# A change to a kernel

A Trainium2 kernel in raw Bass. Each change is traced through the code before it is run; then its result is given, and at the end why.

## The inputs

From the reference program:

~~~python
kernel_name = 'mk_cond_resid_d2_seqx_r2_7e80f1'
_drawn_inputs = setup_inputs
def setup_inputs(seed: int=0):
    np.random.seed(seed)
    _w = jnp.asarray
    def _rec_inputs():
        import jax
        import jax.numpy as jnp
        _rk = jax.random.key(seed)
        x = -7.109e-05 + 0.9999 * jax.random.normal(jax.random.fold_in(_rk, 1), (64, 128, 2048), jnp.float32)
        _lenS = 128 - jax.random.randint(jax.random.fold_in(_rk, 7), (64,), 0, max(1, 128 // 4) + 1, jnp.int32)
        _lenS2 = 128 - jax.random.randint(jax.random.fold_in(_rk, 8), (64,), 0, max(1, 128 // 4) + 1, jnp.int32)
        itok_B_0_15 = jax.random.randint(jax.random.fold_in(_rk, 11), (64,), 0, 16, jnp.int32)
        itok_B_4_50 = jax.random.randint(jax.random.fold_in(_rk, 12), (64,), 4, 51, jnp.int32)
        return (x, itok_B_0_15, itok_B_4_50)
    x, itok_B_0_15, itok_B_4_50 = _rec_inputs()
    def _L0_cond_setup():
        import jax, jax.numpy as jnp
        import numpy as np
        NUM_CONDITIONS = 16
        IN_CH = 128
        OUT_CH = 128
        B = 64
        T = 2048
        key = jax.random.key(seed)
        k_x, k_w, k_c = jax.random.split(key, 3)
        x = jax.random.normal(k_x, (B, IN_CH, T), dtype=jnp.float32)
        bound = float(np.sqrt(6.0 / IN_CH))
        weights = jax.random.uniform(k_w, (NUM_CONDITIONS, IN_CH, OUT_CH), dtype=jnp.float32, minval=-bound, maxval=bound)
        condition = jax.random.randint(k_c, (B,), 0, NUM_CONDITIONS, dtype=jnp.int64)
        return {'x': x, 'weights': weights, 'condition': condition}
    _L0_cond_all = _L0_cond_setup()
    _L0_cond_in = {k: v for k, v in _L0_cond_all.items() if k in ('weights',)}
    del _L0_cond_all
    def _L1_cond_setup():
        import jax, jax.numpy as jnp
        import numpy as np
        RANK = 16
        ALPHA = 16.0
        SCALING = ALPHA / RANK
        key = jax.random.key(seed)
        k1, k2, k3, k4 = jax.random.split(key, 4)
        batch, n_tok, d_in, d_out, n_adapters, rank = (8, 1024, 2048, 2048, 64, RANK)
        x = jax.random.normal(k1, (batch, n_tok, d_in), dtype=jnp.float32)
        A = jax.random.normal(k2, (n_adapters, d_out, rank), dtype=jnp.float32) * 0.02
        B = jax.random.normal(k3, (n_adapters, rank, d_in), dtype=jnp.float32)
        adapter_ids = jax.random.randint(k4, (batch,), 0, n_adapters, dtype=jnp.int32)
        return {'x': x, 'A': A, 'B': B, 'adapter_ids': adapter_ids}
    _L1_cond_all = _L1_cond_setup()
    _L1_cond_in = {k: v for k, v in _L1_cond_all.items() if k in ('A', 'B')}
    del _L1_cond_all
    return {'x': x, 'itok_B_0_15': itok_B_0_15, 'itok_B_4_50': itok_B_4_50, 'L0_cond_weights': _L0_cond_in['weights'], 'L1_cond_A': _L1_cond_in['A'], 'L1_cond_B': _L1_cond_in['B']}
def setup_inputs(seed=0):
    import zlib
    import numpy as np
    out = dict(_drawn_inputs(seed))
    spreads = {}
    factors = {}
    for name, (base, spread) in spreads.items():
        noise = np.random.default_rng([zlib.crc32(name.encode()), seed]).standard_normal(out[name].shape)
        drawn = base * np.exp(spread * noise) if base else spread * noise
        out[name] = jnp.asarray(drawn.astype(out[name].dtype))
    for name, factor in factors.items():
        out[name] = (out[name] * factor).astype(out[name].dtype)
    return out
~~~

## The kernel

This version passes the check below.

~~~python
from contextlib import ExitStack
import concourse.bass as bass
from concourse import mybir
F32 = mybir.dt.float32
F32R = mybir.dt.float32r
I32 = mybir.dt.int32
ALU = mybir.AluOpType
P = 128
BATCHES, CHANNELS, TIME = 64, 128, 2048
CONDITIONS = 16
RANK = 16
HL = 2 * RANK
UNIT = 512
UNITS = TIME // UNIT
CHUNKS = UNIT // P
STRIDE = TIME // P
BODY = 4
TURNS = BATCHES // BODY
SLOTS = BODY * UNITS
AHEAD = 2
BEHIND = UNITS
B_FOLD = TIME // 256
A_PARTS = 4
A_CHUNKS = STRIDE // A_PARTS
def live(count):
    return not (isinstance(count, int) and count <= 0)
def cond_lora_residual(nc, x, cond_ids, adapter_ids, weights, lora_a, lora_b, out):
    a_dram = lora_a.rearrange("n (p j) r -> n p (j r)", j=STRIDE)
    b_dram = lora_b.rearrange("n r (h f) -> n (r h) f", h=B_FOLD)
    with ExitStack() as ctx:
        def sbuf(name, shape, dtype=F32):
            return ctx.enter_context(nc.sbuf_tensor(name, shape, dtype))
        def psum(name):
            return ctx.enter_context(nc.psum_tensor(name, [P, UNIT], F32))
        def sem(name):
            return ctx.enter_context(nc.semaphore(name))
        ident = sbuf("ident", [P, P])
        ident_r = sbuf("ident_r", [P, P], F32R)
        halves_sum = sbuf("halves_sum", [P, RANK])
        m_all = sbuf("m_all", [P, CONDITIONS, P])
        ids = sbuf("ids", [1, 2, BATCHES], I32)
        x_in = [sbuf(f"x_in{k}", [P, TIME]) for k in range(BODY)]
        x_out = [sbuf(f"x_out{k}", [P, TIME]) for k in range(BODY)]
        a_raw = [sbuf(f"a_raw{k}", [P, STRIDE, RANK]) for k in range(BODY)]
        b_raw = [sbuf(f"b_raw{k}", [P, TIME // B_FOLD]) for k in range(BODY)]
        xt_hi = [sbuf(f"xt_hi{u}", [P, UNIT], F32R) for u in range(UNITS)]
        xt_lo = [sbuf(f"xt_lo{u}", [P, UNIT], F32R) for u in range(UNITS)]
        a_hl = [sbuf(f"a_hl{i}", [P, STRIDE, 2, 2, HL], F32R) for i in range(2)]
        at = [sbuf(f"at{i}", [P, TIME], F32R) for i in range(2)]
        bt = [sbuf(f"bt{i}", [P, UNITS * CHUNKS, HL], F32R) for i in range(2)]
        m_sel = [sbuf(f"m_sel{i}", [P, P]) for i in range(2)]
        y_t = sbuf("y_t", [P, P])
        y_rows = [sbuf(f"y_rows{i}", [P, P]) for i in range(2)]
        g = [sbuf(f"g{i}", [P, P], F32R) for i in range(2)]
        t_bank = [psum(f"t_bank{i}") for i in range(2)]
        f_bank = [psum(f"f_bank{i}") for i in range(2)]
        y_bank = [psum(f"y_bank{i}") for i in range(2)]
        a_bank = psum("a_bank")
        small = psum("small")
        e_ps = small[:, 0:RANK]
        g_ps = small[:, P:2 * P]
        b_ps = small[:, 2 * P:4 * P]
        ids_in = sem("ids_in")
        w_in = sem("w_in")
        x_loaded = [sem(f"x_loaded{k}") for k in range(BODY)]
        a_loaded = [sem(f"a_loaded{k}") for k in range(BODY)]
        b_loaded = [sem(f"b_loaded{k}") for k in range(BODY)]
        stored = [sem(f"stored{k}") for k in range(BODY)]
        zeroed = sem("zeroed")
        ident_made = sem("ident_made")
        consts_made = sem("consts_made")
        t_done = sem("t_done")
        hi_done = sem("hi_done")
        lo_done = sem("lo_done")
        y_done = sem("y_done")
        f_done = sem("f_done")
        evacuated = sem("evacuated")
        m_picked = sem("m_picked")
        y_copied = sem("y_copied")
        e_done = sem("e_done")
        rows_copied = sem("rows_copied")
        g_done = sem("g_done")
        g_rounded = sem("g_rounded")
        g_split = sem("g_split")
        a_rounded = sem("a_rounded")
        a_split = sem("a_split")
        b_turned = sem("b_turned")
        b_rounded = sem("b_rounded")
        b_split = sem("b_split")
        a_turned = sem("a_turned")
        at_copied = sem("at_copied")
        block = ctx.enter_context(nc.Block())
        @block.sync
        def _(sp):
            def load_x(q, k):
                sp.dma_start(x_in[k][:], x[BODY * q + k]).then_inc(x_loaded[k], 16)
            def load_a(q, k, adapter):
                sp.dma_start(a_raw[k][:].rearrange("p j r -> p (j r)"),
                             a_dram[adapter]).then_inc(a_loaded[k], 16)
            def load_b(q, k, adapter):
                sp.dma_start(b_raw[k][:], b_dram[adapter]).then_inc(b_loaded[k], 16)
            def adapter_of(batch):
                return sp.value_load(ids[0:1, 1, bass.ds(batch, 1)], min_val=0,
                                     max_val=lora_a.shape[0] - 1)
            sp.dma_start(ids[0:1, 0, :], cond_ids).then_inc(ids_in, 16)
            sp.dma_start(ids[0:1, 1, :], adapter_ids).then_inc(ids_in, 16)
            load_x(0, 0)
            sp.wait_ge(ids_in, 32)
            for k in range(BODY):
                adapter = adapter_of(k)
                load_b(0, k, adapter)
                load_a(0, k, adapter)
                if k == 0:
                    sp.dma_start(m_all[:], weights.rearrange("m c d -> c m d")).then_inc(w_in, 16)
                if 0 < k < BODY - 1:
                    load_x(0, k)
            def turn(q, last):
                for k in range(BODY):
                    b = BODY * q + k
                    if not last:
                        adapter = adapter_of(b + BODY)
                        sp.wait_ge(a_split, b + 1)
                        load_a(q + 1, k, adapter)
                        sp.wait_ge(b_turned, b + 1)
                        load_b(q + 1, k, adapter)
                    if not last or k == 0:
                        if live(UNITS * b):
                            sp.wait_ge(f_done, UNITS * b)
                        if k == 0:
                            load_x(q, BODY - 1)
                        else:
                            load_x(q + 1, k - 1)
                    if live(b):
                        sp.wait_ge(evacuated, UNITS * b)
                        sp.dma_start(out[b - 1], x_out[(k - 1) % BODY][:]).then_inc(stored[(k - 1) % BODY], 16)
            turn(0, False)
            with sp.Fori(1, TURNS - 1) as q:
                turn(q, False)
            turn(TURNS - 1, True)
            sp.wait_ge(evacuated, UNITS * BATCHES)
            sp.dma_start(out[BATCHES - 1], x_out[BODY - 1][:]).then_inc(stored[BODY - 1], 16)
            for k in range(BODY):
                sp.wait_ge(stored[k], 16 * TURNS)
        @block.gpsimd
        def _(pool):
            nc.gpsimd.memset(ident[:], 0.0).then_inc(zeroed, 1)
            pool.wait_ge(zeroed, 1)
            nc.gpsimd.affine_select(out=ident[:], in_=ident[:], compare_op=ALU.not_equal, fill=1.0, base=0,
                                    pattern=[[-1, P]], channel_multiplier=1).then_inc(ident_made, 1)
            def split_a(k, b):
                part = a_hl[k // 2 % 2][:, :, k % 2, :, :]
                hi, lo = part[:, :, :, 0:RANK], part[:, :, :, RANK:HL]
                both = a_raw[k][:].rearrange("p j (o r) -> p j o r", o=1).to_broadcast([P, STRIDE, 2, RANK])
                nc.gpsimd.tensor_copy(hi, both).then_inc(a_rounded, 1)
                pool.wait_ge(a_rounded, b + 1)
                nc.gpsimd.tensor_tensor(lo, both, hi, ALU.subtract).then_inc(a_split, 1)
            pool.wait_ge(ids_in, 32)
            for k in range(BODY - 1):
                pool.wait_ge(a_loaded[k], 16)
                split_a(k, k)
            pool.wait_ge(consts_made, 1)
            def turn(q, last):
                for k in range(BODY):
                    b = BODY * q + k
                    if live(UNITS * (b - 1)):
                        pool.wait_ge(f_done, UNITS * (b - 1))
                    ka, qa = (k + 3) % BODY, q + (k + 3) // BODY
                    if not last or k == 0:
                        pool.wait_ge(a_loaded[ka], 16 * (qa + 1))
                        done = 2 * b + 2 if k % 2 else 2 * b
                        if live(done):
                            pool.wait_ge(a_turned, done)
                    cond = pool.value_load(ids[0:1, 0, bass.ds(b, 1)], min_val=0, max_val=CONDITIONS - 1)
                    nc.gpsimd.tensor_copy(m_sel[k % 2][:], m_all[:, cond, :]).then_inc(m_picked, 1)
                    if not last or k == 0:
                        split_a(ka, b + 3)
            turn(0, False)
            with pool.Fori(1, TURNS - 1) as q:
                turn(q, False)
            turn(TURNS - 1, True)
        @block.scalar
        def _(act):
            def round_unit(s, u):
                i = (u + AHEAD) % UNITS
                act.wait_ge(t_done, s + AHEAD + 1)
                if live(s + AHEAD + 1 - UNITS):
                    act.wait_ge(y_done, s + AHEAD + 1 - UNITS)
                nc.scalar.copy(xt_hi[i][:], t_bank[u % 2][:]).then_inc(hi_done, 1)
            def evacuate(k, u, count):
                act.wait_ge(f_done, count)
                nc.scalar.copy(x_out[k][:, UNIT * u:UNIT * (u + 1)], f_bank[u % 2][:]).then_inc(evacuated, 1)
            round_unit(-2, UNITS - 2)
            round_unit(-1, UNITS - 1)
            def turn(q, first, last):
                for k in range(BODY):
                    for u in range(UNITS):
                        s = SLOTS * q + UNITS * k + u
                        f = (UNITS * k + u - BEHIND - 1) % SLOTS
                        if not (first and UNITS * k + u < BEHIND + 1):
                            if f % UNITS == 0:
                                used = q if UNITS * k + u >= BEHIND + 1 else q - 1
                                if live(used):
                                    act.wait_ge(stored[f // UNITS], 16 * used)
                            evacuate(f // UNITS, f % UNITS, s - BEHIND)
                        if not (last and UNITS * k + u + AHEAD >= SLOTS):
                            round_unit(s, u)
            turn(0, True, False)
            with act.Fori(1, TURNS - 1) as q:
                turn(q, False, False)
            turn(TURNS - 1, False, True)
            for n in range(UNITS * BATCHES - BEHIND - 1, UNITS * BATCHES):
                if n % UNITS == 0:
                    act.wait_ge(stored[BODY - 1], 16 * (TURNS - 1))
                evacuate(n % SLOTS // UNITS, n % UNITS, n + 1)
        @block.vector
        def _(dve):
            def rest_of_unit(s, u):
                i = (u + AHEAD) % UNITS
                dve.wait_ge(hi_done, s + AHEAD + 1)
                nc.vector.tensor_tensor(xt_lo[i][:], t_bank[u % 2][:], xt_hi[i][:], ALU.subtract).then_inc(lo_done, 1)
            def split_b(k, b):
                part = bt[k % 2][:].rearrange("p (h f) c -> p h f c", h=B_FOLD)
                hi, lo = part[:, :, :, 0:RANK], part[:, :, :, RANK:HL]
                turned = b_ps.rearrange("p (f r h) -> p h f r", f=2, h=B_FOLD)
                dve.wait_ge(b_turned, b + 1)
                if live(UNITS * (b - 1)):
                    dve.wait_ge(y_done, UNITS * (b - 1))
                nc.vector.tensor_copy(hi, turned).then_inc(b_rounded, 1)
                dve.wait_ge(b_rounded, b + 1)
                nc.vector.tensor_tensor(lo, turned, hi, ALU.subtract).then_inc(b_split, 1)
            def copy_at(pair, part, count, used_units):
                dve.wait_ge(a_turned, count)
                if live(used_units):
                    dve.wait_ge(f_done, used_units)
                to = at[pair % 2][:].rearrange("m (p j) -> m p j", j=STRIDE)
                nc.vector.tensor_copy(to[:, :, A_CHUNKS * part:A_CHUNKS * (part + 1)],
                                      a_bank[:].rearrange("m (j p) -> m p j", p=P)).then_inc(at_copied, 1)
            def low_rank(k, b):
                i = (k - 1) % 2
                dve.wait_ge(y_done, UNITS * b)
                nc.vector.tensor_copy(y_t[0:HL, :], y_bank[i][0:HL, 0:P]).then_inc(y_copied, 1)
                dve.wait_ge(e_done, b)
                nc.vector.tensor_copy(y_rows[i][:, 4 * RANK * i:4 * RANK * (i + 1)].rearrange("c (n r) -> c n r", r=RANK),
                                      e_ps.rearrange("c (n r) -> c n r", n=1).to_broadcast([P, 4, RANK])).then_inc(rows_copied, 1)
                dve.wait_ge(g_done, b)
                if live(UNITS * (b - 2)):
                    dve.wait_ge(f_done, UNITS * (b - 2))
                nc.vector.tensor_copy(g[i][:], g_ps).then_inc(g_rounded, 1)
                dve.wait_ge(g_rounded, b)
                lo = slice(4 * RANK * i + HL, 4 * RANK * (i + 1))
                nc.vector.tensor_tensor(g[i][lo, :], g_ps[lo, :], g[i][lo, :], ALU.subtract).then_inc(g_split, 1)
            dve.wait_ge(ident_made, 1)
            nc.vector.tensor_copy(ident_r[:], ident[:]).then_inc(zeroed, 1)
            nc.vector.tensor_tensor(halves_sum[:], ident[:, 0:RANK], ident[:, RANK:HL], ALU.add).then_inc(zeroed, 1)
            nc.vector.memset(y_t[:], 0.0).then_inc(zeroed, 1)
            nc.vector.memset(y_rows[0][:], 0.0).then_inc(zeroed, 1)
            nc.vector.memset(y_rows[1][:], 0.0).then_inc(zeroed, 1)
            rest_of_unit(-2, UNITS - 2)
            split_b(0, 0)
            rest_of_unit(-1, UNITS - 1)
            dve.wait_ge(w_in, 16)
            nc.vector.tensor_tensor(m_all[:], m_all[:],
                                    ident[:].rearrange("p (m d) -> p m d", m=1).to_broadcast([P, CONDITIONS, P]),
                                    ALU.add).then_inc(consts_made, 1)
            copy_at(0, 0, 1, 0)
            copy_at(0, 1, 2, 0)
            dve.wait_ge(zeroed, 6)
            def turn(q, first, last):
                for k in range(BODY):
                    b = BODY * q + k
                    for u in range(UNITS):
                        s = SLOTS * q + UNITS * k + u
                        if u == 0 and not (first and k == 0):
                            low_rank(k, b)
                        if not (last and UNITS * k + u + AHEAD >= SLOTS):
                            rest_of_unit(s, u)
                        if u == 1 and not (last and k == BODY - 1):
                            split_b((k + 1) % BODY, b + 1)
                        if u in (0, 2) and not (last and k == BODY - 1):
                            part = u // 2 + (0 if k % 2 else 2)
                            pair = ((k + 1) // 2)
                            start = b + 1 if k % 2 else b
                            copy_at(pair, part, 2 * b + 2 + u // 2 + 1, UNITS * (start - 2))
            turn(0, True, False)
            with dve.Fori(1, TURNS - 1) as q:
                turn(q, False, False)
            turn(TURNS - 1, False, True)
            low_rank(0, BATCHES)
        @block.tensor
        def _(pe):
            def transpose_unit(s, position, turn_of_x):
                k, u = position // UNITS % BODY, position % UNITS
                if u == 0:
                    pe.wait_ge(x_loaded[k], 16 * (turn_of_x + 1))
                if live(s + AHEAD - 1):
                    pe.wait_ge(lo_done, s + AHEAD - 1)
                for c in range(CHUNKS):
                    col = UNIT * u + P * c
                    last = nc.tensor.transpose(t_bank[u % 2][:, P * c:P * (c + 1)], x_in[k][:, col:col + P], ident[:])
                last.then_inc(t_done, 1)
            def y_unit(k, u, s, b):
                pe.wait_ge(lo_done, s + 1)
                if u == 0:
                    pe.wait_ge(b_split, b + 1)
                for c in range(CHUNKS):
                    for half in (xt_hi, xt_lo):
                        last = nc.tensor.matmul(y_bank[k % 2][0:HL, 0:P], bt[k % 2][:, CHUNKS * u + c, :],
                                                half[u][:, P * c:P * (c + 1)],
                                                start=(u == 0 and c == 0 and half is xt_hi),
                                                stop=(u == UNITS - 1 and c == CHUNKS - 1 and half is xt_lo))
                last.then_inc(y_done, 1)
            def sum_halves(k, b):
                pe.wait_ge(y_copied, b)
                nc.tensor.matmul(e_ps, y_t[:], halves_sum[:], start=True, stop=True).then_inc(e_done, 1)
            def mix_low_rank(k, b):
                pe.wait_ge(rows_copied, b)
                nc.tensor.matmul(g_ps, y_rows[(k - 1) % 2][:], m_sel[(k - 1) % 2][:],
                                 start=True, stop=True).then_inc(g_done, 1)
            def mix_unit(k, u, s, b):
                if live(s - BEHIND - 1):
                    pe.wait_ge(evacuated, s - BEHIND - 1)
                if u == 0:
                    pe.wait_ge(m_picked, b)
                nc.tensor.matmul(f_bank[u % 2][:], m_sel[(k - 1) % 2][:],
                                 x_in[(k - 1) % BODY][:, UNIT * u:UNIT * (u + 1)], start=True, stop=False)
            def add_low_rank(k, u, b):
                if u == 0:
                    pe.wait_ge(g_split, b)
                    if k % 2:
                        pe.wait_ge(at_copied, 2 * b + 2)
                nc.tensor.matmul(f_bank[u % 2][:], g[(k - 1) % 2][:],
                                 at[(k - 1) % BODY // 2][:, UNIT * u:UNIT * (u + 1)],
                                 start=False, stop=True).then_inc(f_done, 1)
            def turn_b(k, b):
                for f in range(2):
                    last = nc.tensor.transpose(b_ps[:, P * f:P * (f + 1)], b_raw[k][:, P * f:P * (f + 1)], ident[:])
                last.then_inc(b_turned, 1)
            def turn_a(pair, part, before):
                if live(before):
                    pe.wait_ge(at_copied, before)
                for c in range(A_CHUNKS):
                    j = A_CHUNKS * part + c
                    rows = a_hl[pair % 2][:, j].rearrange("p b d c -> p (b d c)")
                    last = nc.tensor.matmul(a_bank[:, P * c:P * (c + 1)], rows, ident_r[:], start=True, stop=True)
                last.then_inc(a_turned, 1)
            pe.wait_ge(ident_made, 1)
            transpose_unit(-2, 0, 0)
            transpose_unit(-1, 1, 0)
            pe.wait_ge(b_loaded[0], 16)
            turn_b(0, 0)
            pe.wait_ge(zeroed, 6)
            pe.wait_ge(a_split, 2)
            turn_a(0, 0, 0)
            turn_a(0, 1, 1)
            def turn(q, first, last):
                for k in range(BODY):
                    b = BODY * q + k
                    for u in range(UNITS):
                        s = SLOTS * q + UNITS * k + u
                        position = UNITS * k + u + AHEAD
                        behind = not (first and k == 0)
                        if not (last and position >= SLOTS):
                            transpose_unit(s, position, q + position // SLOTS)
                        if u == 0 and behind:
                            sum_halves(k, b)
                        if behind:
                            mix_unit(k, u, s, b)
                        if u == 0 and behind:
                            mix_low_rank(k, b)
                        y_unit(k, u, s, b)
                        if u == 1 and not (last and k == BODY - 1):
                            kb, qb = (k + 1) % BODY, q + (k + 1) // BODY
                            pe.wait_ge(b_loaded[kb], 16 * (qb + 1))
                            turn_b(kb, b + 1)
                        if u in (0, 2) and not (last and k == BODY - 1):
                            if k % 2 and u == 0:
                                pe.wait_ge(a_split, b + 3)
                            turn_a((k + 1) // 2, u // 2 + (0 if k % 2 else 2), 2 * b + 2 + u // 2)
                        if behind:
                            add_low_rank(k, u, b)
            turn(0, True, False)
            with pe.Fori(1, TURNS - 1) as q:
                turn(q, False, False)
            turn(TURNS - 1, False, True)
            for u in range(UNITS):
                if u == 0:
                    sum_halves(0, BATCHES)
                mix_unit(0, u, UNITS * BATCHES + u, BATCHES)
                if u == 0:
                    mix_low_rank(0, BATCHES)
                add_low_rank(0, u, BATCHES)
_INS = ['x', 'itok_B_0_15', 'itok_B_4_50', 'L0_cond_weights', 'L1_cond_A', 'L1_cond_B']
def kernel(**inputs):
    import numpy as np
    import concourse.bacc as bacc
    from concourse.bass_utils import run_bass_kernel_spmd
    nc = bacc.Bacc("TRN2", target_bir_lowering=False, num_devices=1)
    arrays, args = {}, []
    for name in _INS:
        a = np.ascontiguousarray(inputs[name])
        if name.startswith("itok"):
            a = a.reshape(1, -1)
        arrays[f"in_{name}"] = a
        args.append(nc.dram_tensor(f"in_{name}", a.shape, mybir.dt.from_np(a.dtype), kind="ExternalInput").ap())
    out = nc.dram_tensor("out", (BATCHES, CHANNELS, TIME), F32, kind="ExternalOutput").ap()
    cond_lora_residual(nc, *args, out)
    result = run_bass_kernel_spmd(nc, [arrays], core_ids=[0])
    return result.results[0]["out"]
~~~

## The check

Each version is built for the chip and then run in the instruction-level simulator with its race detector on. The run must end, and the outputs must be finite and agree with the reference within bounds. A version can fail by a data race, a semaphore race, a deadlock, NaN or inf, wrong values, a read of memory that it has not written, or a refusal by the build. The simulator fills memory that was never written with NaN and refuses most reads of bytes that still belong to an earlier tile.

## Change 1, to the kernel above

~~~diff
--- before.py
+++ after.py
@@ -5,6 +5,7 @@
 F32R = mybir.dt.float32r
 I32 = mybir.dt.int32
 ALU = mybir.AluOpType
+AX = mybir.AxisListType
 P = 128
 BATCHES, CHANNELS, TIME = 64, 128, 2048
 CONDITIONS = 16
@@ -13,7 +14,8 @@
 UNIT = 512
 UNITS = TIME // UNIT
 CHUNKS = UNIT // P
-STRIDE = TIME // P
+BLOCK = 32
+STRIDE = TIME // BLOCK
 BODY = 4
 TURNS = BATCHES // BODY
 SLOTS = BODY * UNITS
@@ -21,7 +23,7 @@
 BEHIND = UNITS
 B_FOLD = TIME // 256
 A_PARTS = 4
-A_CHUNKS = STRIDE // A_PARTS
+A_BLOCKS = STRIDE // A_PARTS
 def live(count):
     return not (isinstance(count, int) and count <= 0)
 def cond_lora_residual(nc, x, cond_ids, adapter_ids, weights, lora_a, lora_b, out):
@@ -35,17 +37,16 @@
         def sem(name):
             return ctx.enter_context(nc.semaphore(name))
         ident = sbuf("ident", [P, P])
-        ident_r = sbuf("ident_r", [P, P], F32R)
-        halves_sum = sbuf("halves_sum", [P, RANK])
         m_all = sbuf("m_all", [P, CONDITIONS, P])
         ids = sbuf("ids", [1, 2, BATCHES], I32)
         x_in = [sbuf(f"x_in{k}", [P, TIME]) for k in range(BODY)]
         x_out = [sbuf(f"x_out{k}", [P, TIME]) for k in range(BODY)]
-        a_raw = [sbuf(f"a_raw{k}", [P, STRIDE, RANK]) for k in range(BODY)]
+        a_raw = [sbuf(f"a_raw{i}", [P, STRIDE, RANK]) for i in range(2)]
         b_raw = [sbuf(f"b_raw{k}", [P, TIME // B_FOLD]) for k in range(BODY)]
         xt_hi = [sbuf(f"xt_hi{u}", [P, UNIT], F32R) for u in range(UNITS)]
         xt_lo = [sbuf(f"xt_lo{u}", [P, UNIT], F32R) for u in range(UNITS)]
-        a_hl = [sbuf(f"a_hl{i}", [P, STRIDE, 2, 2, HL], F32R) for i in range(2)]
+        a_hl = [sbuf(f"a_hl{i}", [P, STRIDE, HL], F32R) for i in range(2)]
+        at_part = [sbuf(f"at_part{i}", [P, A_BLOCKS, BLOCK]) for i in range(2)]
         at = [sbuf(f"at{i}", [P, TIME], F32R) for i in range(2)]
         bt = [sbuf(f"bt{i}", [P, UNITS * CHUNKS, HL], F32R) for i in range(2)]
         m_sel = [sbuf(f"m_sel{i}", [P, P]) for i in range(2)]
@@ -55,17 +56,18 @@
         t_bank = [psum(f"t_bank{i}") for i in range(2)]
         f_bank = [psum(f"f_bank{i}") for i in range(2)]
         y_bank = [psum(f"y_bank{i}") for i in range(2)]
-        a_bank = psum("a_bank")
         small = psum("small")
-        e_ps = small[:, 0:RANK]
+        e_ps = small[:, 0:P]
         g_ps = small[:, P:2 * P]
-        b_ps = small[:, 2 * P:4 * P]
+        b_ps = psum("b_bank")[:, 0:2 * P]
         ids_in = sem("ids_in")
         w_in = sem("w_in")
+        x0_loaded = [sem(f"x0_loaded{u}") for u in range(UNITS)]
         x_loaded = [sem(f"x_loaded{k}") for k in range(BODY)]
-        a_loaded = [sem(f"a_loaded{k}") for k in range(BODY)]
+        a_loaded = [sem(f"a_loaded{i}") for i in range(2)]
         b_loaded = [sem(f"b_loaded{k}") for k in range(BODY)]
         stored = [sem(f"stored{k}") for k in range(BODY)]
+        ident_zeroed = sem("ident_zeroed")
         zeroed = sem("zeroed")
         ident_made = sem("ident_made")
         consts_made = sem("consts_made")
@@ -88,41 +90,51 @@
         b_rounded = sem("b_rounded")
         b_split = sem("b_split")
         a_turned = sem("a_turned")
-        at_copied = sem("at_copied")
+        at_made = sem("at_made")
         block = ctx.enter_context(nc.Block())
         @block.sync
         def _(sp):
             def load_x(q, k):
                 sp.dma_start(x_in[k][:], x[BODY * q + k]).then_inc(x_loaded[k], 16)
-            def load_a(q, k, adapter):
-                sp.dma_start(a_raw[k][:].rearrange("p j r -> p (j r)"),
-                             a_dram[adapter]).then_inc(a_loaded[k], 16)
-            def load_b(q, k, adapter):
+            def load_a(k, adapter):
+                for copy in range(2):
+                    at_partition = 2 * BLOCK * (k % 2) + BLOCK * copy
+                    sp.dma_start(a_raw[k // 2][at_partition:at_partition + BLOCK].rearrange("p j r -> p (j r)"),
+                                 a_dram[adapter]).then_inc(a_loaded[k // 2], 16)
+            def load_b(k, adapter):
                 sp.dma_start(b_raw[k][:], b_dram[adapter]).then_inc(b_loaded[k], 16)
             def adapter_of(batch):
                 return sp.value_load(ids[0:1, 1, bass.ds(batch, 1)], min_val=0,
                                      max_val=lora_a.shape[0] - 1)
             sp.dma_start(ids[0:1, 0, :], cond_ids).then_inc(ids_in, 16)
             sp.dma_start(ids[0:1, 1, :], adapter_ids).then_inc(ids_in, 16)
-            load_x(0, 0)
-            sp.wait_ge(ids_in, 32)
-            for k in range(BODY):
+            for u in range(UNITS):
+                sp.dma_start(x_in[0][:, UNIT * u:UNIT * (u + 1)],
+                             x[0, :, UNIT * u:UNIT * (u + 1)]).then_inc(x0_loaded[u], 16)
+                if u == 1:
+                    sp.wait_ge(ids_in, 32)
+                    adapter = adapter_of(0)
+                    load_b(0, adapter)
+            load_x(0, 1)
+            load_a(0, adapter)
+            adapter = adapter_of(1)
+            load_b(1, adapter)
+            load_a(1, adapter)
+            sp.dma_start(m_all[:], weights.rearrange("m c d -> c m d")).then_inc(w_in, 16)
+            load_x(0, 2)
+            for k in (2, 3):
                 adapter = adapter_of(k)
-                load_b(0, k, adapter)
-                load_a(0, k, adapter)
-                if k == 0:
-                    sp.dma_start(m_all[:], weights.rearrange("m c d -> c m d")).then_inc(w_in, 16)
-                if 0 < k < BODY - 1:
-                    load_x(0, k)
+                load_b(k, adapter)
+                load_a(k, adapter)
             def turn(q, last):
                 for k in range(BODY):
                     b = BODY * q + k
                     if not last:
                         adapter = adapter_of(b + BODY)
-                        sp.wait_ge(a_split, b + 1)
-                        load_a(q + 1, k, adapter)
+                        sp.wait_ge(a_split, b + 1 if k % 2 else b + 2)
+                        load_a(k, adapter)
                         sp.wait_ge(b_turned, b + 1)
-                        load_b(q + 1, k, adapter)
+                        load_b(k, adapter)
                     if not last or k == 0:
                         if live(UNITS * b):
                             sp.wait_ge(f_done, UNITS * b)
@@ -137,43 +149,44 @@
             with sp.Fori(1, TURNS - 1) as q:
                 turn(q, False)
             turn(TURNS - 1, True)
-            sp.wait_ge(evacuated, UNITS * BATCHES)
-            sp.dma_start(out[BATCHES - 1], x_out[BODY - 1][:]).then_inc(stored[BODY - 1], 16)
+            for u in range(UNITS):
+                sp.wait_ge(evacuated, UNITS * (BATCHES - 1) + u + 1)
+                sp.dma_start(out[BATCHES - 1, :, UNIT * u:UNIT * (u + 1)],
+                             x_out[BODY - 1][:, UNIT * u:UNIT * (u + 1)]).then_inc(stored[BODY - 1], 16)
             for k in range(BODY):
-                sp.wait_ge(stored[k], 16 * TURNS)
+                sp.wait_ge(stored[k], 16 * (TURNS if k < BODY - 1 else TURNS - 1 + UNITS))
         @block.gpsimd
         def _(pool):
-            nc.gpsimd.memset(ident[:], 0.0).then_inc(zeroed, 1)
-            pool.wait_ge(zeroed, 1)
+            nc.gpsimd.memset(ident[:], 0.0).then_inc(ident_zeroed, 1)
+            pool.wait_ge(ident_zeroed, 1)
             nc.gpsimd.affine_select(out=ident[:], in_=ident[:], compare_op=ALU.not_equal, fill=1.0, base=0,
                                     pattern=[[-1, P]], channel_multiplier=1).then_inc(ident_made, 1)
-            def split_a(k, b):
-                part = a_hl[k // 2 % 2][:, :, k % 2, :, :]
-                hi, lo = part[:, :, :, 0:RANK], part[:, :, :, RANK:HL]
-                both = a_raw[k][:].rearrange("p j (o r) -> p j o r", o=1).to_broadcast([P, STRIDE, 2, RANK])
-                nc.gpsimd.tensor_copy(hi, both).then_inc(a_rounded, 1)
-                pool.wait_ge(a_rounded, b + 1)
-                nc.gpsimd.tensor_tensor(lo, both, hi, ALU.subtract).then_inc(a_split, 1)
+            def split_a(k, n):
+                js = slice(STRIDE // 2 * (k % 2), STRIDE // 2 * (k % 2 + 1))
+                raw, part = a_raw[k // 2][:, js, :], a_hl[k // 2][:, js, :]
+                nc.gpsimd.tensor_copy(part[:, :, 0:RANK], raw).then_inc(a_rounded, 1)
+                pool.wait_ge(a_rounded, n + 1)
+                nc.gpsimd.tensor_tensor(part[:, :, RANK:HL], raw, part[:, :, 0:RANK], ALU.subtract).then_inc(a_split, 1)
+            pool.wait_ge(a_loaded[0], 64)
+            split_a(0, 0)
+            split_a(1, 1)
             pool.wait_ge(ids_in, 32)
-            for k in range(BODY - 1):
-                pool.wait_ge(a_loaded[k], 16)
-                split_a(k, k)
             pool.wait_ge(consts_made, 1)
             def turn(q, last):
                 for k in range(BODY):
                     b = BODY * q + k
                     if live(UNITS * (b - 1)):
                         pool.wait_ge(f_done, UNITS * (b - 1))
-                    ka, qa = (k + 3) % BODY, q + (k + 3) // BODY
-                    if not last or k == 0:
-                        pool.wait_ge(a_loaded[ka], 16 * (qa + 1))
-                        done = 2 * b + 2 if k % 2 else 2 * b
-                        if live(done):
-                            pool.wait_ge(a_turned, done)
+                    ka, qa = (k + 2) % BODY, q + (k + 2) // BODY
+                    more = not last or k < BODY - 2
+                    if more and k % 2 == 0:
+                        pool.wait_ge(a_loaded[ka // 2], 64 * (qa + 1))
+                        if live(2 * b):
+                            pool.wait_ge(a_turned, 2 * b)
                     cond = pool.value_load(ids[0:1, 0, bass.ds(b, 1)], min_val=0, max_val=CONDITIONS - 1)
                     nc.gpsimd.tensor_copy(m_sel[k % 2][:], m_all[:, cond, :]).then_inc(m_picked, 1)
-                    if not last or k == 0:
-                        split_a(ka, b + 3)
+                    if more:
+                        split_a(ka, b + 2)
             turn(0, False)
             with pool.Fori(1, TURNS - 1) as q:
                 turn(q, False)
@@ -189,10 +202,18 @@
             def evacuate(k, u, count):
                 act.wait_ge(f_done, count)
                 nc.scalar.copy(x_out[k][:, UNIT * u:UNIT * (u + 1)], f_bank[u % 2][:]).then_inc(evacuated, 1)
+            def place_at(k, part):
+                first = A_BLOCKS * (2 * (k % 2) + part)
+                to = at[k // 2][:].rearrange("m (p j) -> m j p", j=STRIDE)[:, first:first + A_BLOCKS, :]
+                nc.scalar.copy(to, at_part[part][:]).then_inc(at_made, 1)
             round_unit(-2, UNITS - 2)
             round_unit(-1, UNITS - 1)
+            for part in range(2):
+                act.wait_ge(a_turned, part + 1)
+                place_at(0, part)
             def turn(q, first, last):
                 for k in range(BODY):
+                    b = BODY * q + k
                     for u in range(UNITS):
                         s = SLOTS * q + UNITS * k + u
                         f = (UNITS * k + u - BEHIND - 1) % SLOTS
@@ -204,6 +225,11 @@
                             evacuate(f // UNITS, f % UNITS, s - BEHIND)
                         if not (last and UNITS * k + u + AHEAD >= SLOTS):
                             round_unit(s, u)
+                        if u in (1, 2) and not (last and k == BODY - 1):
+                            act.wait_ge(a_turned, 2 * b + 2 + u)
+                            if u == 1 and k % 2 and live(UNITS * (b - 1)):
+                                act.wait_ge(f_done, UNITS * (b - 1))
+                            place_at((k + 1) % BODY, u - 1)
             turn(0, True, False)
             with act.Fori(1, TURNS - 1) as q:
                 turn(q, False, False)
@@ -228,20 +254,17 @@
                 nc.vector.tensor_copy(hi, turned).then_inc(b_rounded, 1)
                 dve.wait_ge(b_rounded, b + 1)
                 nc.vector.tensor_tensor(lo, turned, hi, ALU.subtract).then_inc(b_split, 1)
-            def copy_at(pair, part, count, used_units):
-                dve.wait_ge(a_turned, count)
-                if live(used_units):
-                    dve.wait_ge(f_done, used_units)
-                to = at[pair % 2][:].rearrange("m (p j) -> m p j", j=STRIDE)
-                nc.vector.tensor_copy(to[:, :, A_CHUNKS * part:A_CHUNKS * (part + 1)],
-                                      a_bank[:].rearrange("m (j p) -> m p j", p=P)).then_inc(at_copied, 1)
+            def turn_a(k, part):
+                first = A_BLOCKS * (2 * (k % 2) + part)
+                nc.vector.transpose(at_part[part][:], a_hl[k // 2][:, first:first + A_BLOCKS, :].bitcast(F32)).then_inc(a_turned, 1)
             def low_rank(k, b):
                 i = (k - 1) % 2
                 dve.wait_ge(y_done, UNITS * b)
                 nc.vector.tensor_copy(y_t[0:HL, :], y_bank[i][0:HL, 0:P]).then_inc(y_copied, 1)
                 dve.wait_ge(e_done, b)
-                nc.vector.tensor_copy(y_rows[i][:, 4 * RANK * i:4 * RANK * (i + 1)].rearrange("c (n r) -> c n r", r=RANK),
-                                      e_ps.rearrange("c (n r) -> c n r", n=1).to_broadcast([P, 4, RANK])).then_inc(rows_copied, 1)
+                halves = e_ps[:, 0:HL].rearrange("c (n h r) -> c n r h", n=1, h=2).to_broadcast([P, 4, RANK, 2])
+                rows = y_rows[i][:, 4 * RANK * i:4 * RANK * (i + 1)].rearrange("c (n r) -> c n r", r=RANK)
+                nc.vector.tensor_reduce(rows, halves, AX.X, ALU.add).then_inc(rows_copied, 1)
                 dve.wait_ge(g_done, b)
                 if live(UNITS * (b - 2)):
                     dve.wait_ge(f_done, UNITS * (b - 2))
@@ -250,8 +273,6 @@
                 lo = slice(4 * RANK * i + HL, 4 * RANK * (i + 1))
                 nc.vector.tensor_tensor(g[i][lo, :], g_ps[lo, :], g[i][lo, :], ALU.subtract).then_inc(g_split, 1)
             dve.wait_ge(ident_made, 1)
-            nc.vector.tensor_copy(ident_r[:], ident[:]).then_inc(zeroed, 1)
-            nc.vector.tensor_tensor(halves_sum[:], ident[:, 0:RANK], ident[:, RANK:HL], ALU.add).then_inc(zeroed, 1)
             nc.vector.memset(y_t[:], 0.0).then_inc(zeroed, 1)
             nc.vector.memset(y_rows[0][:], 0.0).then_inc(zeroed, 1)
             nc.vector.memset(y_rows[1][:], 0.0).then_inc(zeroed, 1)
@@ -262,9 +283,10 @@
             nc.vector.tensor_tensor(m_all[:], m_all[:],
                                     ident[:].rearrange("p (m d) -> p m d", m=1).to_broadcast([P, CONDITIONS, P]),
                                     ALU.add).then_inc(consts_made, 1)
-            copy_at(0, 0, 1, 0)
-            copy_at(0, 1, 2, 0)
-            dve.wait_ge(zeroed, 6)
+            dve.wait_ge(a_split, 1)
+            turn_a(0, 0)
+            turn_a(0, 1)
+            dve.wait_ge(zeroed, 3)
             def turn(q, first, last):
                 for k in range(BODY):
                     b = BODY * q + k
@@ -274,13 +296,14 @@
                             low_rank(k, b)
                         if not (last and UNITS * k + u + AHEAD >= SLOTS):
                             rest_of_unit(s, u)
-                        if u == 1 and not (last and k == BODY - 1):
+                        if u == 0 and not (last and k == BODY - 1):
                             split_b((k + 1) % BODY, b + 1)
-                        if u in (0, 2) and not (last and k == BODY - 1):
-                            part = u // 2 + (0 if k % 2 else 2)
-                            pair = ((k + 1) // 2)
-                            start = b + 1 if k % 2 else b
-                            copy_at(pair, part, 2 * b + 2 + u // 2 + 1, UNITS * (start - 2))
+                        if u in (1, 2) and not (last and k == BODY - 1):
+                            if u == 1:
+                                dve.wait_ge(a_split, b + 2)
+                            if live(2 * b + u):
+                                dve.wait_ge(at_made, 2 * b + u)
+                            turn_a((k + 1) % BODY, u - 1)
             turn(0, True, False)
             with dve.Fori(1, TURNS - 1) as q:
                 turn(q, False, False)
@@ -290,8 +313,11 @@
         def _(pe):
             def transpose_unit(s, position, turn_of_x):
                 k, u = position // UNITS % BODY, position % UNITS
-                if u == 0:
-                    pe.wait_ge(x_loaded[k], 16 * (turn_of_x + 1))
+                loads = turn_of_x + 1 - (k == 0)
+                if not live(loads):
+                    pe.wait_ge(x0_loaded[u], 16)
+                elif u == 0:
+                    pe.wait_ge(x_loaded[k], 16 * loads)
                 if live(s + AHEAD - 1):
                     pe.wait_ge(lo_done, s + AHEAD - 1)
                 for c in range(CHUNKS):
@@ -311,7 +337,7 @@
                 last.then_inc(y_done, 1)
             def sum_halves(k, b):
                 pe.wait_ge(y_copied, b)
-                nc.tensor.matmul(e_ps, y_t[:], halves_sum[:], start=True, stop=True).then_inc(e_done, 1)
+                nc.tensor.transpose(e_ps, y_t[:], ident[:]).then_inc(e_done, 1)
             def mix_low_rank(k, b):
                 pe.wait_ge(rows_copied, b)
                 nc.tensor.matmul(g_ps, y_rows[(k - 1) % 2][:], m_sel[(k - 1) % 2][:],
@@ -327,7 +353,7 @@
                 if u == 0:
                     pe.wait_ge(g_split, b)
                     if k % 2:
-                        pe.wait_ge(at_copied, 2 * b + 2)
+                        pe.wait_ge(at_made, 2 * b + 2)
                 nc.tensor.matmul(f_bank[u % 2][:], g[(k - 1) % 2][:],
                                  at[(k - 1) % BODY // 2][:, UNIT * u:UNIT * (u + 1)],
                                  start=False, stop=True).then_inc(f_done, 1)
@@ -335,23 +361,12 @@
                 for f in range(2):
                     last = nc.tensor.transpose(b_ps[:, P * f:P * (f + 1)], b_raw[k][:, P * f:P * (f + 1)], ident[:])
                 last.then_inc(b_turned, 1)
-            def turn_a(pair, part, before):
-                if live(before):
-                    pe.wait_ge(at_copied, before)
-                for c in range(A_CHUNKS):
-                    j = A_CHUNKS * part + c
-                    rows = a_hl[pair % 2][:, j].rearrange("p b d c -> p (b d c)")
-                    last = nc.tensor.matmul(a_bank[:, P * c:P * (c + 1)], rows, ident_r[:], start=True, stop=True)
-                last.then_inc(a_turned, 1)
             pe.wait_ge(ident_made, 1)
             transpose_unit(-2, 0, 0)
             transpose_unit(-1, 1, 0)
             pe.wait_ge(b_loaded[0], 16)
             turn_b(0, 0)
-            pe.wait_ge(zeroed, 6)
-            pe.wait_ge(a_split, 2)
-            turn_a(0, 0, 0)
-            turn_a(0, 1, 1)
+            pe.wait_ge(zeroed, 3)
             def turn(q, first, last):
                 for k in range(BODY):
                     b = BODY * q + k
@@ -367,16 +382,14 @@
                             mix_unit(k, u, s, b)
                         if u == 0 and behind:
                             mix_low_rank(k, b)
+                        if u > 0 and behind:
+                            add_low_rank(k, u, b)
                         y_unit(k, u, s, b)
-                        if u == 1 and not (last and k == BODY - 1):
+                        if u == 0 and not (last and k == BODY - 1):
                             kb, qb = (k + 1) % BODY, q + (k + 1) // BODY
                             pe.wait_ge(b_loaded[kb], 16 * (qb + 1))
                             turn_b(kb, b + 1)
-                        if u in (0, 2) and not (last and k == BODY - 1):
-                            if k % 2 and u == 0:
-                                pe.wait_ge(a_split, b + 3)
-                            turn_a((k + 1) // 2, u // 2 + (0 if k % 2 else 2), 2 * b + 2 + u // 2)
-                        if behind:
+                        if u == 0 and behind:
                             add_low_rank(k, u, b)
             turn(0, True, False)
             with pe.Fori(1, TURNS - 1) as q:
~~~

### Trace

1. The diff, in order.
 - Constants: `STRIDE` becomes 64, `BLOCK` is 32, `A_BLOCKS` is 16; `AX` is added.
 - SBUF: `ident_r` and `halves_sum` go; `a_raw` is two pair slots; `a_hl` is [P,64,32]; `at_part` is new.
 - PSUM: `a_bank` goes, `e_ps` widens to 128 columns, `b_ps` moves to `b_bank`.
 - Semaphores: `x0_loaded`, `ident_zeroed` and `at_made` are new; `a_loaded` is per pair.
 - SP: split first x load, two A copies per batch, new prologue order, final store in four pieces.
 - Pool: `split_a` works on half of j over a pair.
 - ScalarE: `place_at`. VectorE: `turn_a` by transpose, `tensor_reduce`, earlier `split_b`.
 - PE: new first x waits, transpose in `sum_halves`, earlier `turn_b`, moved `add_low_rank`.

2. Does the A layout give the right product? `a_dram[adapter]` is [32, 1024], with time = 64p + j. Batch k fills partitions 64(k%2)+0..31 and +32..63 with the same rows. `a_hl` holds hi in columns 0..15 and lo in 16..31. VectorE transposes 32×32 blocks independently, as the Trainium skill's VectorE page states. Block j therefore becomes `at_part[m, j, p]`, with m over hi then lo in every quadrant. `place_at` writes it through "m (p j) -> m j p", so columns are 64p + j. The g rows of one batch are 32 of hi and 32 of `g - hi`, against two copies of (A hi, A lo). All four cross terms appear. Rows of the other batch meet zeros, from the zeroed half of `y_rows`, and finite `at` rows. The layout holds.

3. Can Pool read an unfilled `a_raw`? `split_a(0, 0)` reads all 128 partitions, so both batches are needed. Two batches times two DMAs give 64, and `pool.wait_ge(a_loaded[0], 64)` asks for all of it. Later, at b=2, ka=0 and the wait is 128; at b=60, ka=2 and it is 1024 = 64·16. SP reloads slot 0 at b=0 after `a_split` 2, at b=1 also 2, at b=4 after 6. Both half-splits have read the slot, and Pool has passed the previous count, so no later DMA can fill in a count.

4. Can `a_hl` be overwritten early? At even b Pool writes the pair b+2, b+3, whose slot last held b-2, b-1. Their four transposes bring `a_turned` to 2b, which is the wait. b=0 has a fresh slot; b=2 waits 4; b=60 waits 120. Odd b is behind the even wait on the same queue. VectorE at b waits `a_split` b+2, which is the split index b+1. The prologue needs only half 0, hence count 1.

5. `at_part` ping-pong: at b, u=1, VectorE refills part 0, last placed as number 2b+1, and waits `at_made` 2b+1. At u=2 it waits 2b+2. ScalarE waits `a_turned` 2b+3 and 2b+4. For b=0 these are 1, 2, 3, 4; for b=62 they are 125, 126, 127, 128. The counts match.

6. Is `at` free and complete? At odd b `place_at` starts the pair b+1 in the slot of b-3, b-2. It waits `f_done` 4(b-1), the end of batch b-2: b=3 waits 8, b=5 waits 16. At even b it finishes the current pair while PE reads the other slot. PE starts a pair at odd k with `at_made` 2b+2: at b=1 that is 4, all four parts.

7. First x loads: positions 0 to 3 with turn 0 give loads 0 and select `x0_loaded[0..3]`. Positions 16 in turn 0 give loads 1 and `x_loaded[0]` ≥ 16, the first plain load into slot 0. In the loop loads is an expression, `live` is true, and u>0 needs no wait. The mix of batch 0 comes after all four waits.

8. Low rank: `nc.tensor.transpose(e_ps, y_t[:], ident[:])` gives [c, m]. Columns 0..31 are hi ranks then lo ranks, and "c (n h r) -> c n r h" reduced over h adds r and r+16. Output is [P,4,16]. There is one PSUM input, with fp32 output in SBUF. `y_t` rows 32..127 are zeroed, and PE waits `zeroed` 3, matching three memsets. `ident_zeroed` now has its own count.

9. PSUM: two each of t, f and y banks, plus `small` and `b_bank`, make eight. Can `turn_b(b+1)` at u=0 overwrite data VectorE still reads? The preceding `y_unit` waited `b_split` b+1, so batch b's split is done. In `small`, `e_ps` is read before `rows_copied`, which PE awaits before writing `g_ps`; PE awaits `g_split` b before the next `e_ps`. Bank-level overlap is closed.

10. Does a cycle arise in steady b=5? PE transposes unit 22, VectorE finishes `low_rank`, and PE runs `y_unit`, `turn_b(6)`, then `add_low_rank`, which needs `g_split` 5 and `at_made` 12 from b=4. VectorE at u=0 needs `hi_done` 23 and `b_turned` 7, neither behind its later work. ScalarE at u=0 needs `f_done` 16; at u=1 it rounds before waiting for `a_turned` 13, while VectorE needs that rounding first. Pool's `a_split` 7 comes from b=4. SP stays loads ahead. In the prologue ScalarE rounds both units before waiting for `a_turned`, so VectorE reaches `turn_a`.

11. Moving `add_low_rank` for u>0 next to its mix keeps start then stop in `f_bank`. `evacuated` s-5 still frees that bank.

12. The end: `evacuated` 253..256 gate four stores; `stored[3]` reaches 240 + 64 = 304 = 16·19. ScalarE's wait for 240 comes before the writes that release them.

13. Operands: the VectorE transpose is SBUF to SBUF at 4 bytes, both sides fp32 by the `bitcast`. The Trainium skill does not say which dtypes or ranks that builder accepts, nor the positional order of `tensor_reduce`. ScalarE writes `at` as F32R, on values already rounded. SBUF use shrinks.

14. Forecast: no fault is found. The riskiest new access is ScalarE's rewrite of `at` while PE reads, closed by `act.wait_ge(f_done, UNITS * (b - 1))`. What remains is a build refusal over the new transpose or reduce forms.

Verdict before the run: it passes the check (chance of passing: 83 in 100).

### Result

The version passed the check.

## Why change 1 passed

A near version failed with a data race:

~~~text
PsumBankConflict: PSUM bank conflict (core 0): DVE READ(small) and the earlier PE WRITE(small) both use PSUM bank 6, partitions 0-31, and nothing orders them: the earlier instruction is PE instruction #77 and engine DVE is only synchronized with PE instructions through #67.
Prior Instruction I-1637 :  PE Matmult out=[dt.float32@small_set+384:[[512, 128], [1, 128]]] in=[dt.float32@ident_set:[[128, 128], [1, 128]], dt.float32@b_raw2_set+128:[[256, 128], [1, 128]]] start_tensor_calc=True stop_tensor_calc=True is_transpose=True tile_size=(128, 128) tile_position=(0, 0)  update:S[b_turned]++1
[cut]
~~~

From that version to this one:

~~~diff
--- before.py
+++ after.py
@@ -60,5 +60,5 @@
         e_ps = small[:, 0:P]
         g_ps = small[:, P:2 * P]
-        b_ps = small[:, 2 * P:4 * P]
+        b_ps = psum("b_bank")[:, 0:2 * P]
         ids_in = sem("ids_in")
         w_in = sem("w_in")
~~~

The weak place is the earlier `turn_b`. PE issues `mix_low_rank`, `y_unit`, `turn_b(kb, b + 1)` and only then the `add_low_rank` that holds `pe.wait_ge(g_split, b)`. While PE writes `b_ps`, VectorE may still be reading `g_ps`. `b_ps = psum("b_bank")[:, 0:2 * P]` keeps the two in different banks.

In the near version both lay in `small`. The message names PE #77, a write at `small_set+384` from `b_raw2_set+128`: the second transpose of `turn_b(2, 2)`, at b=1. VectorE was synchronized through #67. The gap fits the eight `y_unit` matmuls, 68 to 75, then two transposes, 76 and 77, so #67 is the `g_ps` matmul. The read is likely `nc.vector.tensor_copy(g[i][:], g_ps)`. The `e_ps` read is already ordered by `rows_copied`, and the subtract for i=0 starts at partition 32.

The columns are disjoint, but the deciding rule is by bank and 32-partition quadrant. Both the message and the Trainium skill's PSUM page state it.

The old kernel shared the bank safely: `turn_b` ran at u=1, after the `g_split` wait of u=0. Within `b_bank`, `pe.wait_ge(b_split, b + 1)` in `y_unit` precedes the next `turn_b`.

The trace in hindsight. The forecast was right. Step 9 decided it, counting `b_bank` as its own bank and ordering its reuse by `b_split`. It never set `turn_b` against the `g_ps` read, the pair that the separate bank protects.

Step 13 is false at "SBUF use shrinks". Per partition, `a_raw` goes from 4096 to 8192 bytes and `at_part` adds 4096. `a_hl` stays at 16384, and `ident_r` with `halves_sum` frees 576. The net is growth of 7616 bytes, to 147968.

Step 13's doubts about the transpose with `bitcast` and the `tensor_reduce` argument order were open; the pass settles that the build and simulator accept both. Behaviour on a chip was not run.

To carry over. When a PE write is moved ahead of a wait on a VectorE semaphore, list the VectorE reads that the wait used to order and check that each is still ordered by another wait, or else does not share the write's PSUM bank and quadrant, even at other columns.
